# A change to a kernel

A Trainium2 kernel in Tile for eight cores. Each change is traced through the code before it is run; then its result is given, and at the end why.

## The inputs

From the reference program:

~~~python
kernel_name = 'mk_prb_d1_jaxref_r4_dbcecd'
_drawn_inputs = setup_float32
def setup_float32(seed: int=0):
    np.random.seed(seed)
    _w = jnp.asarray
    def _L0_attn_setup():
        import jax, jax.numpy as jnp
        import numpy as np
        B, L, D_IN, D_OUT, H, WIN = (1, 512, 256, 256, 16, 64)
        D_H = D_OUT // H
        key = jax.random.key(0)
        ks = jax.random.split(key, 5)
        s = 0.02
        return {'x': jax.random.normal(ks[0], (B, L, D_IN), dtype=jnp.float32), 'Wq': jax.random.normal(ks[1], (D_IN, D_OUT), dtype=jnp.float32) * s, 'Wk': jax.random.normal(ks[2], (D_IN, D_OUT), dtype=jnp.float32) * s, 'Wv': jax.random.normal(ks[3], (D_IN, D_OUT), dtype=jnp.float32) * s, 'Wo': jax.random.normal(ks[4], (D_OUT, D_IN), dtype=jnp.float32) * s}
    _L0_attn_in = _L0_attn_setup()
    def _L0_ffn_setup():
        import jax, jax.numpy as jnp
        import numpy as np
        EPS = 1e-06
        LN_EPS = 1e-05
        def _absmean_core(W):
            gamma = jnp.mean(jnp.abs(W)) + EPS
            Ws = W / gamma
            Wq = jnp.sign(Ws) * jnp.minimum(jnp.round(jnp.abs(Ws)), 1.0)
            return (Wq, gamma)
        @jax.custom_vjp
        def absmean(W):
            return _absmean_core(W)[0]
        def _absmean_fwd(W):
            Wq, gamma = _absmean_core(W)
            return (Wq, gamma)
        def _absmean_bwd(gamma, g):
            return (g / gamma,)
        absmean.defvjp(_absmean_fwd, _absmean_bwd)
        def layernorm(x, w, b, eps=LN_EPS):
            mu = jnp.mean(x, axis=-1, keepdims=True)
            var = jnp.mean((x - mu) ** 2, axis=-1, keepdims=True)
            return (x - mu) * jax.lax.rsqrt(var + eps) * w + b
        key = jax.random.key(0)
        k1, k2, k3 = jax.random.split(key, 3)
        d, h = (256, 1024)
        B, T = (8, 512)
        return {'x': jax.random.normal(k1, (B, T, d), jnp.float32), 'W_fc': jax.random.normal(k2, (h, d), jnp.float32), 'ln_w': jnp.ones((h,), jnp.float32), 'ln_b': jnp.zeros((h,), jnp.float32), 'W_proj': jax.random.normal(k3, (d, h), jnp.float32)}
    _L0_ffn_in = _L0_ffn_setup()
    _d = {'L0_attn_x': _L0_attn_in['x'], 'L0_attn_Wq': _L0_attn_in['Wq'], 'L0_attn_Wk': _L0_attn_in['Wk'], 'L0_attn_Wv': _L0_attn_in['Wv'], 'L0_attn_Wo': _L0_attn_in['Wo'], 'L0_ffn_W_fc': _L0_ffn_in['W_fc'], 'L0_ffn_ln_w': _L0_ffn_in['ln_w'], 'L0_ffn_ln_b': _L0_ffn_in['ln_b'], 'L0_ffn_W_proj': _L0_ffn_in['W_proj']}
    _x0 = _d['L0_attn_x']
    _d['L0_attn_x'] = jax.random.normal(jax.random.fold_in(jax.random.key(0), 1), (8, 512, 256), dtype=_x0.dtype)
    del _x0
    return _d
def setup_float32(seed=0):
    import zlib
    import numpy as np
    out = dict(_drawn_inputs(seed))
    spreads = {'L0_ffn_ln_w': (1.0, 0.2), 'L0_ffn_ln_b': (0.0, 0.1)}
    factors = {'L0_attn_Wq': 8.0, 'L0_attn_Wk': 8.0, 'L0_attn_Wv': 8.0, 'L0_attn_Wo': 8.0}
    for name, (base, spread) in spreads.items():
        noise = np.random.default_rng([zlib.crc32(name.encode()), seed]).standard_normal(out[name].shape)
        drawn = base * np.exp(spread * noise) if base else spread * noise
        out[name] = jnp.asarray(drawn.astype(out[name].dtype))
    for name, factor in factors.items():
        out[name] = (out[name] * factor).astype(out[name].dtype)
    return out
def setup_inputs():
    return {k: jnp.asarray(v).astype(jnp.bfloat16) for k, v in setup_float32(0).items()}
~~~

## The kernel

This version passes the check below.

~~~python
import concourse.bass as bass
import concourse.tile as tile
from concourse import mybir
from concourse.libnrt import (
    PhysicalAddress,
    get_dma_mask_from_physical,
    logical_to_physical_core_id,
)
FP32 = mybir.dt.float32
BF16 = mybir.dt.bfloat16
ALU = mybir.AluOpType
ACTF = mybir.ActivationFunctionType
ENG = mybir.EngineType
ALL8 = ("core_a", "core_b", "hbm")
CHIP = [list(range(8))]
def input_shard_spec():
    return {
        "L0_attn_x": (ALL8, None, None),
        "L0_ffn_W_fc": (ALL8, None),
        "L0_ffn_W_proj": (None, ALL8),
        "L0_ffn_ln_w": (ALL8,),
        "L0_ffn_ln_b": (ALL8,),
    }
def _root_of(arm):
    r = arm.logical % 8
    return logical_to_physical_core_id(arm.logical - r, arm.node_id_4, trn_type="TRN2")
def kernel(tc, ins, outs):
    nc = tc.nc
    out = outs[0]
    x = ins["L0_attn_x"]
    with (
        tc.sbuf_pool(name="const", bufs=1) as cp,
        tc.sbuf_pool(name="big", bufs=1) as bp,
        tc.sbuf_pool(name="work", bufs=4) as wp,
        tc.psum_pool(name="psc", bufs=2) as psc,
        tc.psum_pool(name="pmm", bufs=2) as pmm,
        tc.psum_pool(name="ppc", bufs=2) as ppc,
        tc.manual_schedule(engines={ENG.PE, ENG.Activation, ENG.DVE, ENG.Pool, ENG.SP}),
    ):
        x_sb = bp.tile([128, 4, 256], BF16, name="x_sb")
        xv = x[0].rearrange("(t p) d -> p t d", p=128)
        wfc = bp.tile([128, 256], BF16, name="wfc")
        wpj = bp.tile([128, 2, 128], BF16, name="wpj")
        W = {n: bp.tile([128, 2, 256], BF16, name=n) for n in ("Wq", "Wk", "Wv", "Wo")}
        lw2 = cp.tile([128, 2], BF16, name="lw2")
        def load_w(e, n):
            e.dma_start(out=W[n][:], in_=ins["L0_attn_" + n][:, :].rearrange("(c p) n -> p c n", p=128))
        nc.sync.dma_start(out=x_sb[:, 0:2], in_=xv[:, 0:2])
        nc.scalar.dma_start(out=x_sb[:, 2:4], in_=xv[:, 2:4])
        nc.sync.dma_start(out=wfc[:], in_=ins["L0_ffn_W_fc"][:, :])
        nc.scalar.dma_start(out=wpj[:], in_=ins["L0_ffn_W_proj"][:, :].rearrange("(c p) h -> p c h", p=128))
        load_w(nc.sync, "Wq")
        load_w(nc.sync, "Wk")
        load_w(nc.sync, "Wv")
        nc.sync.dma_start(out=lw2[:, 0:1], in_=ins["L0_ffn_ln_w"][:].unsqueeze(1))
        nc.sync.dma_start(out=lw2[:, 1:2], in_=ins["L0_ffn_ln_b"][:].unsqueeze(1))
        load_w(nc.sync, "Wo")
        wz = cp.tile([128, 512], BF16, name="wz")
        nc.vector.memset(wz[:], 0.0)
        ones = cp.tile([128, 128], BF16, name="ones")
        nc.vector.memset(ones[:], 1.0)
        zm = cp.tile([128, 64], BF16, name="zm")
        nc.vector.memset(zm[:], -20.0)
        hm_a = cp.tile([128, 2, 4], FP32, name="hm_a")
        nc.vector.memset(hm_a[:], 0.25)
        onesf = cp.tile([128, 128], FP32, name="onesf")
        nc.vector.memset(onesf[:], 1.0)
        eps5 = cp.tile([128, 1], FP32, name="eps5")
        nc.vector.memset(eps5[:], 1e-5)
        xnT = bp.tile([128, 2, 512], BF16, name="xnT")
        kT = bp.tile([128, 2, 576], BF16, name="kT")
        nc.vector.memset(kT[:, :, 0:64], 0.0)
        vt = bp.tile([128, 4, 2, 16, 17], BF16, name="vt")
        nc.vector.memset(vt[:, :, 1, :, 16:17], 1.0)
        nc.vector.memset(vt[0:64, 0, 0], 0.0)
        MW = 520
        mine = bp.tile([128, MW], BF16, name="mine")
        nc.vector.memset(mine[:, 512:MW], 1.0 / 1024)
        inv = cp.tile([128, 1], BF16, name="inv")
        nc.vector.memset(inv[:], 1.0 / 1024)
        tot1 = bp.tile([128, 2], FP32, name="tot1")
        tot8 = bp.tile([128, 8, 2], FP32, name="tot8")
        every = bp.tile([128, 8, MW], BF16, name="every")
        recv = [bp.tile([128, 8, 256], BF16, name=f"recv{t}") for t in range(4)]
        mhalf = cp.tile([128, 4], FP32, name="mhalf")
        nc.gpsimd.memset(mhalf[:], -0.5)
        ident = cp.tile([128, 128], BF16, name="ident")
        nc.gpsimd.affine_select(out=ident[:], in_=ones[:], pattern=[[-1, 128]], compare_op=ALU.is_equal,
                                fill=0.0, base=0, channel_multiplier=1)
        hm_b = cp.tile([128, 2, 4], FP32, name="hm_b")
        nc.gpsimd.affine_select(out=hm_b[:], in_=hm_a[:], pattern=[[-64, 2], [-16, 4]], compare_op=ALU.is_ge,
                                fill=0.0, base=0, channel_multiplier=1)
        hm_c = cp.tile([128, 2, 4], FP32, name="hm_c")
        nc.gpsimd.affine_select(out=hm_c[:], in_=hm_b[:], pattern=[[64, 2], [16, 4]], compare_op=ALU.is_ge,
                                fill=0.0, base=15, channel_multiplier=-1)
        mkT = cp.tile([128, 128], BF16, name="mkT")
        for r in range(2):
            p = slice(64 * r, 64 * r + 64)
            nc.gpsimd.affine_select(out=mkT[p, 0:64], in_=zm[p, :], pattern=[[1, 64]], compare_op=ALU.is_ge,
                                    fill=-1e30, base=-1, channel_multiplier=-1)
            nc.gpsimd.affine_select(out=mkT[p, 64:128], in_=zm[p, :], pattern=[[-1, 64]], compare_op=ALU.is_ge,
                                    fill=-1e30, base=0, channel_multiplier=1)
        with tc.collective(replica_groups=CHIP, shared_outs=[tot8[:], every[:]] + [r_[:, 1:8] for r_ in recv], sems=6) as cc:
            junkp = psc.tile([128, 2, 512], FP32, name="junkp", tag="sc")
            for k in range(8):
                nc.tensor.matmul(junkp[:, k % 2], ones[:], wz[:], start=True, stop=True)
            st = wp.tile([128, 4, 6], FP32, name="st")
            mv = wp.tile([128, 4, 2], FP32, name="mv")
            rs = wp.tile([128, 4], FP32, name="rs")
            ve = wp.tile([128, 4], FP32, name="ve")
            xn = bp.tile([128, 4, 256], BF16, name="xn")
            hm = cp.tile([128, 4], FP32, name="hm")
            id2 = cp.tile([128, 64], BF16, name="id2")
            asum = wp.tile([128, 2], FP32, name="asum")
            junk = wp.tile([128, 256], BF16, name="junk")
            junk2 = wp.tile([128, 256], BF16, name="junk2")
            def bn(t):
                nc.vector.bn_stats(st[:, t], x_sb[:, t])
            def ag(t):
                nc.vector.bn_aggr(mv[:, t], st[:, t])
            def rstd(t):
                nc.vector.tensor_scalar(ve[:, t:t + 1], mv[:, t, 1:2], 1e-5, None, ALU.add)
                nc.gpsimd.tensor_tensor(rs[:, t:t + 1], ve[:, t:t + 1], mhalf[:, 0:1], ALU.pow)
            def xnorm(t):
                nc.vector.tensor_scalar(xn[:, t], x_sb[:, t], mv[:, t, 0:1], rs[:, t:t + 1], ALU.subtract, ALU.mult)
            def xtr(t, pool, tag):
                pxt = pool.tile([128, 2, 128], BF16, name="pxt", tag=tag)
                for c in range(2):
                    nc.tensor.transpose(pxt[:, c], xn[:, t, c * 128:(c + 1) * 128], ident[:])
                return pxt
            def xev(t, pxt):
                if t < 2:
                    nc.scalar.copy(xnT[:, :, 128 * t:128 * t + 128], pxt[:])
                else:
                    nc.vector.tensor_copy(xnT[:, :, 128 * t:128 * t + 128], pxt[:])
            nc.scalar.activation(junk[:], wfc[:], ACTF.Abs, accum_out=asum[:, 0:1])
            nc.scalar.activation(junk2[:], wpj[:].rearrange("p c h -> p (c h)"), ACTF.Abs, accum_out=asum[:, 1:2])
            bn(0)
            bn(1)
            ag(0)
            ag(1)
            rstd(0)
            rstd(1)
            bn(2)
            nc.vector.tensor_tensor(hm[:], hm_c[:, 0], hm_c[:, 1], ALU.add)
            bn(3)
            xnorm(0)
            ag(2)
            ag(3)
            rstd(2)
            xnorm(1)
            rstd(3)
            nc.vector.tensor_tensor(id2[:], ident[:, 0:64], ident[:, 64:128], ALU.add)
            xnorm(2)
            xnorm(3)
            xev(0, xtr(0, pmm, "mm"))
            xev(1, xtr(1, pmm, "mm"))
            ptot = psc.tile([128, 2], FP32, name="ptot", tag="sc")
            nc.tensor.matmul(ptot[:], onesf[:], asum[:], start=True, stop=True)
            nc.vector.tensor_copy(tot1[:], ptot[:])
            inc = cc.remote_dma_broadcast_einops(tot8[:], tot1[:], remote_sem=cc.sems[0], repeat="R p f -> S p R f")
            cc.wait_inc(cc.sems[0], inc, acquire=[tot8[:]])
            qm = bp.tile([128, 2, 8, 4, 64], BF16, name="qm")
            qT = bp.tile([128, 2, 512], BF16, name="qT")
            def proj_mm(w, hf, pool, tag):
                pq = pool.tile([128, 2, 256], FP32, name="p" + w, tag=tag)
                for g in range(2):
                    for c in range(2):
                        nc.tensor.matmul(pq[:, g], W[w][:, c, g * 128:(g + 1) * 128],
                                         xnT[:, c, 256 * hf:256 * hf + 256], start=c == 0, stop=c == 1)
                return pq
            def q_evac(pq, hf):
                nc.scalar.copy(qT[:, :, 256 * hf:256 * hf + 256], pq[:])
            def k_evac(pq, hf):
                nc.scalar.copy(kT[:, :, 64 + 256 * hf:320 + 256 * hf], pq[:])
            def q_mask(hf):
                for i in range(4):
                    nc.vector.tensor_scalar(qm[:, :, 4 * hf:4 * hf + 4, i, :],
                                            qT[:, :, 256 * hf:256 * hf + 256].rearrange("p g (b q) -> p g b q", q=64),
                                            hm[:, i:i + 1], None, ALU.mult)
            def v_mm(hf, pool, tag):
                pv = pool.tile([128, 2, 256], FP32, name="pv", tag=tag)
                for u in range(2):
                    t = 2 * hf + u
                    for c in range(2):
                        nc.tensor.matmul(pv[:, u], xnT[:, c, 128 * t:128 * t + 128], W["Wv"][:, c, :], start=c == 0, stop=c == 1)
                return pv
            def v_evac(pv, hf):
                ts = slice(2 * hf, 2 * hf + 2)
                nc.scalar.copy(vt[:, ts, 1, :, 0:16], pv[:].rearrange("p u (h d) -> p u h d", d=16))
                n = 2 - hf
                nc.sync.dma_start(out=vt[64:128, ts, 0], in_=vt[0:64, ts, 1])
                nc.sync.dma_start(out=vt[0:64, 2 * hf + 1:2 * hf + 1 + n, 0], in_=vt[64:128, 2 * hf:2 * hf + n, 1])
            def scores(n):
                t, g = divmod(n, 2)
                ps = psc.tile([128, 2, 4, 2, 64], FP32, name="ps", tag="sc")
                rows = [slice(0, 64), slice(64, 128)]
                for r in range(2):
                    nc.tensor.matmul(ps[:, r].rearrange("p i b q -> p (i b q)"), mkT[rows[r], :],
                                     id2[rows[r], :].unsqueeze(1).to_broadcast([64, 8, 64]),
                                     start=True, stop=False, tile_position=(64 * r, 0))
                for bb in range(2):
                    b = 2 * t + bb
                    for r in range(2):
                        nc.tensor.matmul(ps[:, r, :, bb, :], kT[rows[r], g, 64 * b:64 * b + 128],
                                         qm[rows[r], g, b], start=False, stop=bb == 1, tile_position=(64 * r, 0))
                return ps
            def expo(ps):
                pr = wp.tile([128, 8, 128], BF16, name="pr")
                nc.scalar.activation(pr[:].rearrange("p h q -> p (h q)"), ps[:].rearrange("p r i b q -> p (r i b q)"), ACTF.Exp)
                return pr
            pcs_ = {}
            def pvmm(n, pr):
                t, g = divmod(n, 2)
                if g == 0:
                    pcs_[t] = ppc.tile([128, 2, 8, 17], FP32, name="pc", tag="pc")
                pc = pcs_[t]
                for h in range(8):
                    for bb in range(2):
                        nc.tensor.matmul(pc[64 * bb:64 * bb + 64, g, h, :], pr[:, h, 64 * bb:64 * bb + 64],
                                         vt[:, t, bb, g * 8 + h, :], start=True, stop=True, tile_position=(0, 64 * bb))
            cxs = {}
            cT = bp.tile([128, 4, 2, 128], BF16, name="cT")
            base = bp.tile([128, 4, 256], FP32, name="base")
            rd = bp.tile([128, 4, 2, 8], FP32, name="rd")
            def norm(t):
                pc = pcs_[t]
                cx = wp.tile([128, 2, 8, 16], BF16, name="cx")
                nc.vector.reciprocal(rd[:, t], pc[:, :, :, 16])
                nc.vector.tensor_tensor(cx[:], pc[:, :, :, 0:16], rd[:, t].unsqueeze(3).to_broadcast([128, 2, 8, 16]), ALU.mult)
                cxs[t] = cx
            def ctr(t):
                pt = pmm.tile([128, 2, 128], BF16, name="pt", tag="mm")
                for g in range(2):
                    nc.tensor.transpose(pt[:, g], cxs[t][:, g].rearrange("p h d -> p (h d)"), ident[:])
                nc.vector.tensor_copy(cT[:, t], pt[:])
            def wo(t):
                po = pmm.tile([128, 256], FP32, name="po", tag="mm")
                for c in range(2):
                    nc.tensor.matmul(po[:], cT[:, t, c], W["Wo"][:, c, :], start=c == 0, stop=c == 1)
                nc.vector.tensor_tensor(base[:, t], po[:], x_sb[:, t], ALU.add)
            pr = {}
            pq0 = proj_mm("Wq", 0, ppc, "pc")
            px2 = xtr(2, pmm, "mm")
            px3 = xtr(3, pmm, "mm")
            pk0 = proj_mm("Wk", 0, ppc, "pc")
            pv0 = v_mm(0, psc, "sc")
            pq1 = None
            xev(2, px2)
            xev(3, px3)
            q_evac(pq0, 0)
            k_evac(pk0, 0)
            v_evac(pv0, 0)
            q_mask(0)
            pq1 = proj_mm("Wq", 1, pmm, "mm")
            pk1 = proj_mm("Wk", 1, pmm, "mm")
            q_evac(pq1, 1)
            q_mask(1)
            ps = scores(0)
            pr[0] = expo(ps)
            k_evac(pk1, 1)
            ps = scores(1)
            pr[1] = expo(ps)
            pv1 = v_mm(1, ppc, "pc")
            v_evac(pv1, 1)
            ps = scores(2)
            pr[2] = expo(ps)
            ps = scores(3)
            pr[3] = expo(ps)
            th = wp.tile([128, 2], FP32, name="th")
            nth = wp.tile([128, 2], FP32, name="nth")
            nc.vector.tensor_reduce(th[:], tot8[:].rearrange("p r f -> p f r"), mybir.AxisListType.X, ALU.add)
            nc.vector.tensor_scalar(nth[:], th[:], -0.5 / 262144.0, -0.5e-6, ALU.mult, ALU.add)
            nc.vector.tensor_scalar(th[:], th[:], 0.5 / 262144.0, 0.5e-6, ALU.mult, ALU.add)
            tern = []
            tbs = []
            ws = (wfc[:], wpj[:].rearrange("p c h -> p (c h)"))
            for i in range(2):
                tb = wp.tile([128, 256], BF16, name="tb")
                nc.vector.tensor_scalar(tb[:], ws[i], nth[:, i:i + 1], None, ALU.is_lt)
                tbs.append(tb)
            for i in range(2):
                tt = bp.tile([128, 256], BF16, name=f"tern{i}")
                nc.vector.scalar_tensor_tensor(tt[:], ws[i], th[:, i:i + 1], tbs[i][:], ALU.is_gt, ALU.subtract)
                tern.append(tt)
            pvmm(0, pr[0])
            pvmm(1, pr[1])
            pw = pmm.tile([128, 4, 128], BF16, name="pw", tag="mm")
            for i in range(2):
                for c in range(2):
                    nc.tensor.transpose(pw[:, 2 * i + c], tern[i][:, c * 128:(c + 1) * 128], ident[:])
            tpT = bp.tile([128, 2, 128], BF16, name="tpT")
            nc.vector.tensor_copy(tpT[:], pw[:, 2:4])
            nc.vector.tensor_copy(mine[:, 0:256], pw[:, 0:2].rearrange("p a b -> p (a b)"))
            nc.vector.tensor_scalar(mine[:, 256:512], tpT[:].rearrange("p a b -> p (a b)"), lw2[:, 0:1], None, ALU.mult)
            norm(0)
            ps = scores(4)
            pr[4] = expo(ps)
            pbp = pmm.tile([128, 2, 2], FP32, name="pbp", tag="mm")
            for c in range(2):
                nc.tensor.matmul(pbp[:, :, c], tpT[:, c], lw2[:], start=True, stop=True)
            nc.vector.tensor_copy(mine[:, 513:517], pbp[:].rearrange("p a c -> p (a c)"))
            nc.vector.tensor_tensor(mine[:, 517:519], pbp[:, 0], mine[:, 513:515], ALU.subtract)
            inc = cc.remote_dma_broadcast_einops(every[:], mine[:], remote_sem=cc.sems[1], repeat="R p f -> S p R f")
            cc.wait_inc(cc.sems[1], inc, acquire=[every[:]])
            ps = scores(5)
            pr[5] = expo(ps)
            ctr(0)
            pvmm(2, pr[2])
            pvmm(3, pr[3])
            norm(1)
            wo(0)
            ps = scores(6)
            pr[6] = expo(ps)
            ps = scores(7)
            pr[7] = expo(ps)
            ctr(1)
            pvmm(4, pr[4])
            pvmm(5, pr[5])
            norm(2)
            wo(1)
            def ffn1(t):
                ph = psc.tile([128, 8, 128], FP32, name="ph", tag="sc")
                for j in range(8):
                    for c in range(2):
                        nc.tensor.matmul(ph[:, j], every[:, j, c * 128:(c + 1) * 128], xnT[:, c, 128 * t:128 * t + 128],
                                         start=c == 0, stop=c == 1)
                return ph
            def gelu(ph):
                gT = wp.tile([128, 8, 128], BF16, name="gT")
                nc.scalar.activation(gT[:].rearrange("p j n -> p (j n)"), ph[:].rearrange("p j n -> p (j n)"), ACTF.Gelu)
                return gT
            def sq(gT):
                g2 = wp.tile([128, 8, 128], BF16, name="g2")
                nc.vector.tensor_tensor(g2[:], gT[:], gT[:], ALU.mult)
                return g2
            bsum = wp.tile([128, 6], FP32, name="bsum")
            csc = wp.tile([128, 2], FP32, name="csc")
            b16 = wp.tile([128, 6], BF16, name="b16")
            pb = pmm.tile([128, 2, 256], FP32, name="pb", tag="mm")
            bc = bp.tile([128, 2, 256], FP32, name="bc")
            gT = {}
            g2 = {}
            ph = ffn1(0)
            gT[0] = gelu(ph)
            nc.vector.tensor_reduce(bsum[:], every[:, :, 513:519].rearrange("p r f -> p f r"), mybir.AxisListType.X, ALU.add)
            nc.vector.tensor_copy(b16[:, 0:2], bsum[:, 2:4])
            nc.vector.scalar_tensor_tensor(csc[:], bsum[:, 0:2], -1.0, bsum[:, 4:6], ALU.mult, ALU.subtract)
            nc.vector.tensor_copy(b16[:, 2:4], csc[:])
            nc.vector.tensor_tensor(b16[:, 4:6], csc[:], b16[:, 2:4], ALU.subtract)
            pvmm(6, pr[6])
            pvmm(7, pr[7])
            ctr(2)
            norm(3)
            for c in range(2):
                nc.tensor.matmul(pb[:, 0, c * 128:(c + 1) * 128], b16[:, c:c + 1].to_broadcast([128, 128]), ident[:],
                                 start=True, stop=True)
            for c in range(2):
                for k in range(2):
                    nc.tensor.matmul(pb[:, 1, c * 128:(c + 1) * 128], b16[:, 2 + 2 * k + c:3 + 2 * k + c].to_broadcast([128, 128]),
                                     ident[:], start=k == 0, stop=k == 1)
            nc.scalar.copy(bc[:], pb[:])
            ph = ffn1(1)
            gT[1] = gelu(ph)
            wo(2)
            ctr(3)
            g2[0] = sq(gT[0])
            base2 = {}
            def addbias(t):
                base2[t] = bp.tile([128, 256], FP32, name=f"base2_{t}")
                nc.gpsimd.tensor_tensor(base2[t][:], base[:, t], bc[:, 0], ALU.add)
            for t in range(3):
                addbias(t)
            def ffn2(gT, g2, first):
                pg = pmm.tile([128, 258], FP32, name="pg", tag="mm")
                if first:
                    for k, g_ in enumerate((gT, g2)):
                        for j in range(8):
                            nc.tensor.matmul(pg[:, 256 + k:257 + k], g_[:, j], inv[:], start=j == 0, stop=j == 7)
                n = 256 if first else 257
                for j in range(8):
                    nc.tensor.matmul(pg[:, 0:n], gT[:, j], every[:, j, 256:256 + n], start=j == 0, stop=j == 7)
                if not first:
                    for j in range(8):
                        nc.tensor.matmul(pg[:, 257:258], g2[:, j], inv[:], start=j == 0, stop=j == 7)
                return pg
            def stats(t, pg):
                m2 = wp.tile([128, 1], FP32, name="m2")
                nc.vector.scalar_tensor_tensor(m2[:], pg[:, 256:257], pg[:, 256:257], eps5[:], ALU.mult, ALU.subtract)
                va = wp.tile([128, 1], FP32, name="va")
                nc.vector.tensor_scalar(va[:], pg[:, 257:258], m2[:], 1e-5, ALU.subtract, ALU.max)
                rr = wp.tile([128, 1], FP32, name="rr")
                nc.gpsimd.tensor_tensor(rr[:], va[:], mhalf[:, 0:1], ALU.pow)
                return rr
            def center(t, pg):
                tm = wp.tile([128, 256], FP32, name="tm")
                nc.vector.scalar_tensor_tensor(tm[:], bc[:, 1], pg[:, 256:257], pg[:, 0:256], ALU.mult, ALU.add)
                return tm
            def fin(t, tm, rr):
                nc.vector.scalar_tensor_tensor(recv[t][:, 0], tm[:], rr[:], base2[t][:], ALU.mult, ALU.add)
            def fin_last(t, pg, rr):
                nr = wp.tile([128, 1], FP32, name="nr")
                nc.vector.tensor_tensor(nr[:], pg[:, 256:257], rr[:], ALU.mult)
                u = wp.tile([128, 256], FP32, name="u")
                nc.vector.scalar_tensor_tensor(u[:], bc[:, 1], nr[:], base2[t][:], ALU.mult, ALU.add)
                nc.vector.scalar_tensor_tensor(recv[t][:, 0], pg[:, 0:256], rr[:], u[:], ALU.mult, ALU.add)
            def send(t):
                sem = cc.sems[2 + t]
                for arm in tc.SwitchCoreId([ENG.Pool, ENG.SP], n=256):
                    r = arm.logical % 8
                    root = _root_of(arm)
                    if r:
                        pa_ = PhysicalAddress.from_phys(root, node_id=arm.node_id_4)
                        mask = get_dma_mask_from_physical(int(arm) % 128, root)
                        cc.remote_dma(recv[t][:, r], recv[t][:, 0], remote_sem=sem, pid=pa_.pnc,
                                      routing_id=pa_.rid, dma_engine_mask=mask)
                    else:
                        tot = 0
                        for k in range(1, 8):
                            ph_ = logical_to_physical_core_id(arm.logical + k, arm.node_id_4, trn_type="TRN2")
                            tot += bin(get_dma_mask_from_physical(ph_, root)).count("1")
                        cc.wait_inc(sem, tot, acquire=[recv[t][:, 1:8]])
                        tok = slice(t * 128, (t + 1) * 128)
                        nc.sync.dma_start(out=out[:, tok, :].rearrange("r p d -> p r d"), in_=recv[t][:])
            pg = {}
            rr = {}
            tm = {}
            pg[0] = ffn2(gT[0], g2[0], False)
            wo(3)
            addbias(3)
            ph = ffn1(2)
            gT[2] = gelu(ph)
            g2[1] = sq(gT[1])
            ph = ffn1(3)
            gT[3] = gelu(ph)
            rr[0] = stats(0, pg[0])
            tm[0] = center(0, pg[0])
            g2[2] = sq(gT[2])
            fin(0, tm[0], rr[0])
            send(0)
            pg[1] = ffn2(gT[1], g2[1], False)
            rr[1] = stats(1, pg[1])
            tm[1] = center(1, pg[1])
            g2[3] = sq(gT[3])
            fin(1, tm[1], rr[1])
            send(1)
            pg[2] = ffn2(gT[2], g2[2], False)
            rr[2] = stats(2, pg[2])
            pg[3] = ffn2(gT[3], g2[3], True)
            rr[3] = stats(3, pg[3])
            tm[2] = center(2, pg[2])
            fin(2, tm[2], rr[2])
            send(2)
            fin_last(3, pg[3], rr[3])
            send(3)
~~~

## The check

Each version is built for the chip and then run in the instruction-level simulator with its race detector on. The run must end, and the outputs must be finite and agree with the reference within bounds. A version can fail by a data race, a semaphore race, a deadlock, NaN or inf, wrong values, a read of memory that it has not written, or a refusal by the build. The simulator fills memory that was never written with NaN and refuses most reads of bytes that still belong to an earlier tile. Tile gives a tile its slot at its first write; tiles of one tag take their slots in the order in which the code first writes them, while other ready work may be reordered; a deadlock over slots is found when the kernel is built.

## Change 1, to the kernel above

~~~diff
--- before.py
+++ after.py
@@ -13,6 +13,7 @@
 ENG = mybir.EngineType
 ALL8 = ("core_a", "core_b", "hbm")
 CHIP = [list(range(8))]
+LO, HI = 1e-30, 1e30
 def input_shard_spec():
     return {
         "L0_attn_x": (ALL8, None, None),
@@ -319,6 +320,68 @@
             pvmm(5, pr[5])
             norm(2)
             wo(1)
+            def guard():
+                rdf = rd[:].rearrange("p t g h -> p (t g h)")
+                cl = wp.tile([128, 64], FP32, name="cl")
+                nc.vector.tensor_scalar(cl[:], rdf, LO, HI, ALU.max, ALU.min)
+                eq = wp.tile([128, 64], FP32, name="eq")
+                cnt = wp.tile([128, 1], FP32, name="cnt")
+                nc.vector.scalar_tensor_tensor(eq[:], cl[:], 1.0, rdf, ALU.mult, ALU.is_equal, accum_out=cnt[:])
+                pf = ppc.tile([128, 1], FP32, name="pf", tag="pc")
+                nc.tensor.matmul(pf[:], onesf[:], cnt[:], start=True, stop=True)
+                flag = wp.tile([128, 1], mybir.dt.int32, name="flag")
+                nc.vector.tensor_copy(flag[:], pf[:])
+                return nc.values_load(flag[0:1, 0:1], engines=[ENG.PE, ENG.DVE, ENG.Pool], min_val=0, max_val=8192)
+            def exact():
+                ebase = wp.tile([128, 1], FP32, name="ebase")
+                nc.gpsimd.memset(ebase[:], 2.718281828459045)
+                rows = [slice(0, 64), slice(64, 128)]
+                fa = ppc.tile([128, 512], FP32, name="fa", tag="pc")
+                pc = ppc.tile([128, 2, 8, 17], FP32, name="pce", tag="pc")
+                sc4 = fa[:].rearrange("p (i k) -> p i k", k=128)
+                tp8 = fa[:].bitcast(BF16).rearrange("p (h k) -> p h k", k=128)
+                for t in range(4):
+                    for g in range(2):
+                        se = wp.tile([128, 8, 128], FP32, name="se")
+                        for r in range(2):
+                            for bb in range(2):
+                                b = 2 * t + bb
+                                q = slice(64 * bb, 64 * bb + 64)
+                                pos = (64 * r, 64 * bb)
+                                nc.tensor.matmul(sc4[q], id2[rows[r], :], mkT[rows[r], :].unsqueeze(1).to_broadcast([64, 4, 128]),
+                                                 start=True, stop=False, tile_position=pos)
+                                for i in range(4):
+                                    nc.tensor.matmul(sc4[q, i], qm[rows[r], g, b, i], kT[rows[r], g, 64 * b:64 * b + 128],
+                                                     start=False, stop=i == 3, tile_position=pos)
+                            nc.vector.tensor_copy(se[:, 4 * r:4 * r + 4], sc4)
+                        if t == 0:
+                            nc.vector.memset(se[0:64, :, 0:64], -1e30)
+                        mx = wp.tile([128, 8], FP32, name="mx")
+                        nc.vector.tensor_reduce(mx[:], se[:], mybir.AxisListType.X, ALU.max)
+                        nc.vector.tensor_tensor(se[:], se[:], mx[:].unsqueeze(2).to_broadcast([128, 8, 128]), ALU.subtract)
+                        nc.vector.tensor_scalar(se[:], se[:], -87.0, None, ALU.max)
+                        ee = wp.tile([128, 8, 128], BF16, name="ee")
+                        nc.gpsimd.tensor_tensor(ee[:].rearrange("p h k -> p (h k)"), ebase[:].to_broadcast([128, 1024]),
+                                                se[:].rearrange("p h k -> p (h k)"), ALU.pow)
+                        for h in range(8):
+                            nc.tensor.transpose(tp8[:, h], ee[:, h], ident[:])
+                        pre = wp.tile([128, 8, 128], BF16, name="pr")
+                        nc.vector.tensor_copy(pre[:], tp8)
+                        for h in range(8):
+                            for bb in range(2):
+                                q = slice(64 * bb, 64 * bb + 64)
+                                nc.tensor.matmul(pc[q, g, h, :], pre[:, h, q], vt[:, t, bb, g * 8 + h, :],
+                                                 start=True, stop=True, tile_position=(0, 64 * bb))
+                    cx = wp.tile([128, 2, 8, 16], BF16, name="cx")
+                    nc.vector.reciprocal(rd[:, t], pc[:, :, :, 16])
+                    nc.vector.tensor_tensor(cx[:], pc[:, :, :, 0:16], rd[:, t].unsqueeze(3).to_broadcast([128, 2, 8, 16]), ALU.mult)
+                    for g in range(2):
+                        nc.tensor.transpose(tp8[:, g], cx[:, g].rearrange("p h d -> p (h d)"), ident[:])
+                    nc.vector.tensor_copy(cT[:, t], tp8[:, 0:2])
+                    for c in range(2):
+                        nc.tensor.matmul(fa[:, 0:256], cT[:, t, c], W["Wo"][:, c, :], start=c == 0, stop=c == 1)
+                    nc.vector.tensor_tensor(base[:, t], fa[:, 0:256], x_sb[:, t], ALU.add)
+                    nc.gpsimd.tensor_tensor(base2[t][:], base[:, t], bc[:, 0], ALU.add)
             def ffn1(t):
                 ph = psc.tile([128, 8, 128], FP32, name="ph", tag="sc")
                 for j in range(8):
@@ -433,6 +496,9 @@
             g2[1] = sq(gT[1])
             ph = ffn1(3)
             gT[3] = gelu(ph)
+            good = guard()
+            with tc.If(good != 8192):
+                exact()
             rr[0] = stats(0, pg[0])
             tm[0] = center(0, pg[0])
             g2[2] = sq(gT[2])
~~~

### Trace

1. Hunks in order.
 - `LO, HI = 1e-30, 1e30`: two module constants.
 - `guard()`: reads `rd`; new tiles `cl`, `eq`, `cnt`, `flag` in `wp`, and `pf` in `ppc`, tag "pc".
 - `exact()`: `ebase`, `se`, `mx`, `ee` in `wp`; reuse of tags "pr" and "cx"; `fa` and `pce` under "pc"; rewrites `rd`, `cT`, `base`, `base2`.
 - After `gT[3] = gelu(ph)`: `good = guard()` and `with tc.If(good != 8192): exact()`.

2. Names. `guard` and `exact` are defined before `base2`, `bc` and `pg` exist, but are called after `ph = ffn1(3)`. By then `bc` has been written by `nc.scalar.copy(bc[:], pb[:])`, and `addbias(0..2)` plus `addbias(3)` have filled `base2[0..3]`. `pc` inside `exact` is a local. The names resolve.

3. Does `guard` read unwritten parts of `rd`? `rd` is [128,4,2,8], and each `norm(t)` writes `rd[:, t]` from `pc[:, :, :, 16]`. norm(0), norm(1), norm(2) and norm(3) all precede the call. That gives 4·2·8 = 64 columns on 128 partitions, all written, and `p (t g h)` is contiguous.

4. Value of the flag. Each in-range element has `cl == rdf`, so `is_equal` gives 1.0 and a summed `cnt` is 64. The fp32 ones matmul gives 64·128 = 8192, exact in fp32 and in int32, and within `max_val=8192`. Is `rd` in range? The scores carry −20 from `zm`; Wq and Wk have spread 0.16, normalised x over 256 terms gives q and k near 2.6, and a 16-term dot times 0.25 has a spread near 6.5. Denominators then lie within many decades of 1e-9, well inside 1e-30 to 1e30. With a summing `accum_out` the branch is skipped on these inputs. If the accumulator folded otherwise the count would differ and `exact` would run, so `exact` must itself be right.

5. PSUM slots. Pools: `psc` 2×2 banks, `pmm` 2, `ppc` 2, eight in all. `pf` needs 4 bytes, `fa` 2048, `pce` 1088, each at most one bank, so the "pc" tag does not grow. Sequence on "pc": pcs_[2], pcs_[3], `pf`, `fa`, `pce`. `pf` takes pcs_[2]'s slot, last read by norm(2). `fa` (first written by the mask matmul) takes pcs_[3]'s, last read by norm(3). `pce` (first written by the PV matmul) takes `pf`'s, last read by the `flag` copy. No later code uses "pc", and nothing waits on a tile needed afterwards.

6. SBUF slots. "pr" gets eight tiles in `exact`, in four slots; pr[4..7] were last read by pvmm(7), earlier. "cx" gets four; cxs[3] was last read by `ctr(3)`, earlier. New per-buffer bytes are se 4096, ee 2048, and under 1 KiB of small tiles; times four is about 28 KiB. The big and work pools are near 70 and 50 KiB, far below the roughly 208 KiB usable.

7. Score matmul in `exact`, t=0, g=0, r=0, bb=0. lhsT `id2[0:64]` is [64,64], an identity since `id2` is the sum of the two halves of `ident`; rhs is [64,4,128] = 512 columns; output `sc4[0:64]` is one bank on two quadrants. It deposits mkT[q,k], the transpose of what `scores` deposits. Then for i=0..3 `qm[rows,g,b,i]` [64,64] against `kT` [64,128] adds into `sc4[q, i]` with start=False. The first matmul set those bits, so all four accumulate. bb=1 starts on partitions 64–127, whose quadrants differ, so its clear leaves bb=0 intact.

8. Could r=0 and r=1 collide, being different row tiles in one bank? The Trainium skill (PSUM page) says two TensorE writes from different row tiles into one bank × quadrant can collide. Between them stands `nc.vector.tensor_copy(se[:, 4 * r:4 * r + 4], sc4)`, which reads both column halves after r=0's writes; r=1 must wait for that read. After r=1 the second copy precedes the chain to the `tp8` transposes, and the `pre` copy precedes the next g's mask matmul. At the end of t, the `cT` copy precedes the Wo matmul and the `base` add precedes the next t. The suspicion closes on those copies.

9. Head and key layout. `se[:, 4r+i]` matches `pr`'s (r i) order. `tp8[:, h]` is [k, 128 queries], 8·128 bf16 = 2048 bytes, exactly `fa`. `pre[:, h, q]` against `vt[:, t, bb, g*8+h]` reproduces `pvmm`. Last trip t=3, g=1, bb=1: b=7, kT columns 448–575, within 576; vt head 15, within 16. For t=0 the memset hides the absent previous block on queries 0–63, keys 0–63, consistent with zero `vt[0:64,0,0]`.

10. `pc` matmuls each use start=True without later accumulation; first_mm clears bits, not data, so g=0's values survive g=1. Reciprocal reads all 16 denominators after both g passes.

11. Operand legality. Pool operands (`ebase`, `se`, `ee`, `base`, `bc`, `base2`) are all SBUF; the skill's GpSimd page bars only PSUM. DVE inputs: at most one from PSUM per instruction (`pc` with `rd`, `fa` with `x_sb`). Paired SBUF inputs start at partition 0. Subtracted scores are floored at −87, so the power is finite and the row maximum gives 1. `tp8` is bf16 like its input `ee` and `cx`.

12. Control. The register is loaded on PE, DVE and Pool; every instruction of `exact` is on those three, so neither Activation nor SP needs the branch. No remote DMA or `cc` semaphore is inside, so cores taking different sides keep the send counts. The `flag` write precedes the loads as a tracked dependency. Whether the conditional combines with manual scheduling cannot be settled from the lines, though `SwitchCoreId` already branches on Pool and SP here.

13. After the branch `fin` and `fin_last` read `base2` on DVE; the Pool rewrite in the branch is a tracked tile access before it. `pg[0]` in `pmm` is untouched by `exact`.

14. No fault was found. The riskiest access is `fa`, shared by two row tiles and the bf16 transposes; the DVE copies out of it close it. The remaining risk is the builder's handling of the branch and of `accum_out`. The forecast is that the version passes.

Verdict before the run: it passes the check (chance of passing: 80 in 100).

### Result

The version passed the check.

## Why change 1 passed

A near version deadlocked:

~~~text
concourse.bass_interp.DeadlockException: Deadlock detected!
Tile pe_755 (needed by I-722, BassTileConditionalBlock from kernel.py::488) is waiting for a slot of tag 'mm' of pool 'pmm' (bufs=2); only 1 of that tag's slots is held (by pg_638), but this control-flow block can't start until as many are free as its body uses.
If the tiles on a line above must be live at the same time, raise bufs= for their tag or give some of them another tag.
Core 0, ins I-1228, InstTensorScalarPtr from kernel.py::440 deadlocked waiting for instruction I-722, BassTileConditionalBlock from kernel.py::488 to start in instruction I-1228
[cut]
~~~

From that version to this one:

~~~diff
--- before.py
+++ after.py
@@ -337,19 +337,22 @@
                 nc.gpsimd.memset(ebase[:], 2.718281828459045)
                 rows = [slice(0, 64), slice(64, 128)]
+                fa = ppc.tile([128, 512], FP32, name="fa", tag="pc")
+                pc = ppc.tile([128, 2, 8, 17], FP32, name="pce", tag="pc")
+                sc4 = fa[:].rearrange("p (i k) -> p i k", k=128)
+                tp8 = fa[:].bitcast(BF16).rearrange("p (h k) -> p h k", k=128)
                 for t in range(4):
                     for g in range(2):
-                        ps = psc.tile([128, 2, 4, 128], FP32, name="pse", tag="sc")
+                        se = wp.tile([128, 8, 128], FP32, name="se")
                         for r in range(2):
                             for bb in range(2):
                                 b = 2 * t + bb
-                                o = ps[64 * bb:64 * bb + 64, r]
-                                nc.tensor.matmul(o, id2[rows[r], :], mkT[rows[r], :].unsqueeze(1).to_broadcast([64, 4, 128]),
-                                                 start=True, stop=False, tile_position=(64 * r, 64 * bb))
+                                q = slice(64 * bb, 64 * bb + 64)
+                                pos = (64 * r, 64 * bb)
+                                nc.tensor.matmul(sc4[q], id2[rows[r], :], mkT[rows[r], :].unsqueeze(1).to_broadcast([64, 4, 128]),
+                                                 start=True, stop=False, tile_position=pos)
                                 for i in range(4):
-                                    nc.tensor.matmul(ps[64 * bb:64 * bb + 64, r, i], qm[rows[r], g, b, i],
-                                                     kT[rows[r], g, 64 * b:64 * b + 128], start=False, stop=i == 3,
-                                                     tile_position=(64 * r, 64 * bb))
-                        se = wp.tile([128, 8, 128], FP32, name="se")
-                        nc.vector.tensor_copy(se[:], ps[:].rearrange("p r i k -> p (r i) k"))
+                                    nc.tensor.matmul(sc4[q, i], qm[rows[r], g, b, i], kT[rows[r], g, 64 * b:64 * b + 128],
+                                                     start=False, stop=i == 3, tile_position=pos)
+                            nc.vector.tensor_copy(se[:, 4 * r:4 * r + 4], sc4)
                         if t == 0:
                             nc.vector.memset(se[0:64, :, 0:64], -1e30)
@@ -361,13 +364,22 @@
                         nc.gpsimd.tensor_tensor(ee[:].rearrange("p h k -> p (h k)"), ebase[:].to_broadcast([128, 1024]),
                                                 se[:].rearrange("p h k -> p (h k)"), ALU.pow)
-                        pe = pmm.tile([128, 8, 128], BF16, name="pe", tag="mm")
                         for h in range(8):
-                            nc.tensor.transpose(pe[:, h], ee[:, h], ident[:])
+                            nc.tensor.transpose(tp8[:, h], ee[:, h], ident[:])
                         pre = wp.tile([128, 8, 128], BF16, name="pr")
-                        nc.vector.tensor_copy(pre[:], pe[:])
-                        pvmm(2 * t + g, pre)
-                    norm(t)
-                    ctr(t)
-                    wo(t)
+                        nc.vector.tensor_copy(pre[:], tp8)
+                        for h in range(8):
+                            for bb in range(2):
+                                q = slice(64 * bb, 64 * bb + 64)
+                                nc.tensor.matmul(pc[q, g, h, :], pre[:, h, q], vt[:, t, bb, g * 8 + h, :],
+                                                 start=True, stop=True, tile_position=(0, 64 * bb))
+                    cx = wp.tile([128, 2, 8, 16], BF16, name="cx")
+                    nc.vector.reciprocal(rd[:, t], pc[:, :, :, 16])
+                    nc.vector.tensor_tensor(cx[:], pc[:, :, :, 0:16], rd[:, t].unsqueeze(3).to_broadcast([128, 2, 8, 16]), ALU.mult)
+                    for g in range(2):
+                        nc.tensor.transpose(tp8[:, g], cx[:, g].rearrange("p h d -> p (h d)"), ident[:])
+                    nc.vector.tensor_copy(cT[:, t], tp8[:, 0:2])
+                    for c in range(2):
+                        nc.tensor.matmul(fa[:, 0:256], cT[:, t, c], W["Wo"][:, c, :], start=c == 0, stop=c == 1)
+                    nc.vector.tensor_tensor(base[:, t], fa[:, 0:256], x_sb[:, t], ALU.add)
                     nc.gpsimd.tensor_tensor(base2[t][:], base[:, t], bc[:, 0], ALU.add)
             def ffn1(t):
~~~

The likeliest place to break was PSUM slots at `with tc.If(good != 8192)`. `pg[0] = ffn2(gT[0], g2[0], False)` is written before the branch, while its readers, `stats(0, pg[0])` and `center(0, pg[0])`, come after it. So one of the two "mm" slots is held across the block.

The near version's body used "mm" for `pe`, and again through `ctr(t)` and `wo(t)`. The message states the rule: the block "can't start until as many are free as its body uses". With bufs=2 and one slot held by `pg_638`, the body's need could not be met. I-1228, likely in `stats(0, ...)` or `center(0, ...)`, waited for block I-722, which waited for the slot that those readers free.

The passing body takes PSUM only from `ppc`: `fa` and `pce`, two "pc" slots. Both can be free at entry. `norm(3)` has read `pcs_[3]`, and `nc.vector.tensor_copy(flag[:], pf[:])` has read `pf`, before the branch; no later code uses "pc". Scores, transposes and the Wo product share `fa`, one 2048-byte bank. That reuse is ordered by the DVE reads of `fa` (the copies, and the `base` add after the Wo product), among them `nc.vector.tensor_copy(se[:, 4 * r:4 * r + 4], sc4)` between the two row tiles.

On a chip. No chip run of this version is shown, and a pass in the simulator leaves that open.

The trace in hindsight. The forecast was right. Steps 5 and 13 decided it: the "pc" slots are free at the branch, and `pg[0]` "is untouched by `exact`". Neither step states the rule in the message, that a block claims its body's slots before it starts, so the danger was closed without being named.

Step 6 is false in one figure: the work pool is not "near ... 50 KiB". Its tiles before the change sum to 10,484 bytes per buffer, 41,936 for four, about 41 KiB unpadded; the conclusion stands.

The result settles step 12's doubt: the conditional builds under manual scheduling. It does not show which side of the branch ran. If step 4's count of 8192 is right, `exact()` was skipped and its values were not run; step 4 rests on an assumed summing `accum_out`.

To carry over. To carry over, when adding a Tile conditional, count per tag the slots its body uses, less those its own tiles already hold, against those free at entry; under a `tc.manual_schedule` of all engines, as here, a tile written before the block and read only after it on one of the block's own engines, like `pg[0]` on DVE, holds its slot throughout.
